# A change to a kernel

A Trainium2 kernel in raw Bass. Each change is traced through the code before it is run; then its result is given, and at the end why.

## The inputs

From the reference program:

~~~python
kernel_name = 'mk_adaln_ffn_d2_seqx_r8_590d56'
~~~

The reference program's inputs, by name, type and shape:

~~~text
x: float32 [16, 128, 256]
cond_2048: float32 [16, 256]
L0_cond_Wq: float32 [128, 128]
L0_cond_Wo: float32 [128, 128]
L0_ffn_lut: float32 [16]
L0_ffn_gate_idx: int32 [688, 256]
L0_ffn_up_idx: int32 [688, 256]
L0_ffn_down_idx: int32 [256, 688]
L1_cond_W_emb: float32 [256, 512]
L1_cond_b_emb: float32 [512]
L1_cond_g_norm: float32 [256]
L1_cond_W_qkv: float32 [256, 768]
L1_cond_g_q: float32 [16]
L1_cond_g_k: float32 [16]
L1_cond_W_out: float32 [256, 256]
L1_ffn_Wr: float32 [256, 4]
L1_ffn_br: float32 [4]
L1_ffn_Wg: float32 [4, 256, 1024]
L1_ffn_Wu: float32 [4, 256, 1024]
L1_ffn_Wd: float32 [4, 1024, 256]
~~~

## The kernel

This version passes the check below. Parts that the changes do not touch are left out, as marked.

~~~python
from contextlib import ExitStack
import numpy as np
import concourse.bass as bass
from concourse import mybir
F32 = mybir.dt.float32
BF16 = mybir.dt.bfloat16
I32 = mybir.dt.int32
ALU = mybir.AluOpType
ACT = mybir.ActivationFunctionType
AX = mybir.AxisListType
P = 128
B, D, T = 16, 128, 256
KT = T // P
H0, DK0 = 8, 16
PAIRS = H0 // 2
# ... lines 16 to 19 left out
LUT = 16
H1, DK1 = 16, 16
EPS = 1e-6
E, FF = 4, 1024
# ... lines 24 to 29 left out
REST = ROW - T
# ... lines 31 to 33 left out
LG = 8
LPC = 512 // (2 * LG)
LCOLS = LPC * LG
LUSED = 2 * GCOLS + MT * T
# ... lines 38 to 44 stand in the diff
NEWTON = 3
C_V = C_ROWS + SLOTS
C_G = C_V + 1
C_R = C_G + LG
C_T = C_R + P
C_BV = C_T + 1
C_N = C_BV + B
def constants():
    c = np.zeros((P, C_N), np.float32)
# ... lines 54 to 62 stand in the diff
    c[:, C_G:C_G + LG] = p[:, None] // LUT == np.arange(LG)
    c[:, C_R:C_R + P] = np.arange(P)
    c[:, C_T] = p
# ... lines 66 to 72 stand in the diff
        def sem(name):
            return ctx.enter_context(nc.semaphore(name))
        PA, PB, PC, PD = (ctx.enter_context(nc.psum_tensor(n, [P, 1024], F32)) for n in ("PA", "PB", "PC", "PD"))
        cst = sb("cst", [P, C_N])
        ident = cst[:, C_ID:C_ID + P]
        identb = sb("identb", [P, P], BF16)
        ones = sb("ones", [P, P])
        ck = sb("ck", [P, KT, B])
# ... lines 81 to 84 left out
        def f32(*shape):
            n = int(np.prod(shape))
            v = arena[:, at[0]:at[0] + n]
            at[0] += n
            return v
# ... lines 90 to 95 left out
        all_hi, all_lo = w_parts[:, 0:3 * HALF], w_parts[:, 3 * HALF:6 * HALF]
        (wg_hi, wu_hi, wd_hi), (wg_lo, wu_lo, wd_lo) = ([v[:, k * HALF:(k + 1) * HALF] for k in range(3)]
                                                        for v in (all_hi, all_lo))
# ... lines 99 to 105 stand in the diff
        at_w0 = at[0]
        w0t = bf(2, WCOLS).rearrange("p (h c) -> p h c", h=2)
        w0_hi, w0_lo = w0t[:, 0, :], w0t[:, 1, :]
        idx = arena[:, at_w0:at_w0 + WCOLS].bitcast(I32)
        idxb = arena[:, at_c:at_c + WCOLS // 2].bitcast(BF16)
        at_lookup = at[0]
        hot = bf(2, LHOT).rearrange("p (a c) -> p a c", a=2)
# ... lines 113 to 117 left out
        def w0(w, which, kt, m):
# ... lines 119 to 127 left out
        def part(shape, dt=F32):
            n = int(np.prod(shape[1:])) * (1 if dt == F32 else 2) // (1 if dt == F32 else 4)
            v = small[:, small_at[0]:small_at[0] + n]
            small_at[0] += n
            assert small_at[0] <= SMALL
            if dt != F32:
                v = v.bitcast(dt)
            names = "abcd"[:len(shape) - 1]
            if len(names) == 1:
                return v
            return v.rearrange(f"p ({' '.join(names)}) -> p {' '.join(names)}", **dict(zip(names, shape[1:])))
        wq1 = sb("wq1", [P, P])
        wq3 = sb("wq3", [P, PAIRS, 2, 4, 16])
# ... lines 141 to 152 stand in the diff
        mcol = part([P, KT, PAIRS, P], BF16)
        probs = sb("probs", [P, 4, 1024])
        vu = sb("vu", [P, 2, KT, H0, HS])
        cq = part([P, 2 * T])
        cn = part([P, T])
# ... lines 158 to 164 stand in the diff
        small_at[0] = 0
        wemb = sb("wemb", [P, KT, 2 * T])
        bemb = sb("bemb", [P, 4])
        gnorm = sb("gnorm", [P, KT])
        gcol = sb("gcol", [P, KT, B])
        scol = sb("scol", [P, KT, B])
        wqkv = sb("wqkv", [P, KT, 3 * T])
        gqk = sb("gqk", [P, 2, DK1])
        gg = sb("gg", [P, DK1])
        gb = sb("gb", [P, 1])
        w2 = sb("w2", [P, KT, T + E])
        w2T = sb("w2T", [P, KT, T])
        wr = sb("wr", [P, KT, E])
        br = sb("br", [P, E])
# ... lines 179 to 188 left out
        qk = part([P, 2, H1, DK1])
# ... lines 190 to 203 left out
        ex = sb("ex", [P, B, E])
# ... lines 205 to 209 left out
        first = sb("first", [P, E])
        place = sb("place", [P, B, E])
        slotf = sb("slotf", [P, B])
        slot = sb("slot", [P, B], I32)
        tef = sb("tef", [P, SLOTS])
        te = sb("te", [P, SLOTS], I32)
        pad = wst[0:1, 2, 0:REST]
# ... lines 217 to 223 left out
        asel = part([P, B, P], BF16)
        eq = part([P, B, SLOTS])
        gs, hh = probs[:, 0, :], probs[:, 1, :]
        hT_hi, hT_lo = (probs[:, 2, n * 512:(n + 1) * 512].bitcast(BF16) for n in range(2))
        xT_hi, xT_lo = (probs[:, 3, n * T:(n + 1) * T].bitcast(BF16).rearrange("p (n t) -> p n t", n=2) for n in range(2))
        yo = probs[:, 3, 512:1024].rearrange("p (n t) -> p n t", n=2)
        S = {}
# ... lines 231 to 239 stand in the diff
            "ssq", "rstd", "nwx", "xr", "xt3", "xnT", "qkv", "sq", "raw", "mean", "ms", "nw", "qkn", "qg", "h4", "l4",
            "qT", "qTe", "kTe", "s3", "e3", "v1", "c3", "cq1", "rd3", "on", "oT", "t3", "te3", "lg",
            "wst00", "wst10", "wst20", "wst01", "wst11", "wst21", "wsh0", "wsh1", "wsl0", "wsl1", "wsl2",
            "rv", "r", "rx", "rp", "te", "slot", "rows", "asel", "bsel", "inv", "tokn",
            "xld0", "xld1", "res0", "res1", "tT", "th", "tl", "gu", "gs", "uu", "hm", "hT", "hTh", "hTl", "y", "yo", "so0", "so1")
# ... lines 245 to 288 stand in the diff
            def keep_tokens(b):
                sp.wait_ge(S["te3"], b + 1)
                sp.dma_start(tok_x[bass.ds(b * P, P), :], rows[:, bass.ds(b, 1), 0:T].rearrange("p b t -> p (b t)")
                             ).then_inc(S["kept"], 16)
            def weight_pieces(u, par):
                for n in range(3):
                    if not (isinstance(u, int) and u < 2):
                        sp.wait_ge(S[f"wsl{n}"], u - 1)
                    sp.dma_start(wst[:, n, par * SUB:(par + 1) * SUB], w_all[:, bass.ds(u * PIECE + n * SUB, SUB)]
                                 ).then_inc(S[f"wst{n}{par}"], 16)
# ... lines 299 to 309 left out
            sp.wait_ge(S["rows"], 1)
            sp.dma_start(tok_r[0:TOK, T:REST].rearrange("(b p) t -> p b t", p=P), rows[:, :, 2 * T:ROW], allow_slow_non_contiguous=True).then_inc(S["wkept"], 16)
        @block.gpsimd
        def _(pool):
            nc.gpsimd.memset(ones[:], 1.0).then_inc(S["ones"], 1)
            nc.gpsimd.memset(wz[:], 0.0).then_inc(S["ones"], 1)
            nc.gpsimd.memset(pad, 0.0).then_inc(S["ones"], 1)
            def context_parts(b):
                pool.wait_ge(S["c"], b + 1)
                o = bass.ds(b * P, P)
                c32 = c_out.rearrange("p (k t) -> p k t", k=KT)
                nc.gpsimd.tensor_tensor(c_hi[:, :, o], c32, wz[:].unsqueeze(2).broadcast_to([P, KT, P]), ALU.add
# ... lines 322 to 375 stand in the diff
            pool.dma_start(tok_x[TOK:TOK + 1, :], pad[:, 0:T]).then_inc(S["pad"], 16)
            pool.dma_start(tok_r[TOK:TOK + 1, :], pad).then_inc(S["pad"], 16)
            pool.wait_ge(S["x1"], B)
            def weight_high(u, par):
                if not (isinstance(u, int) and u < 2):
                    pool.wait_ge(S["wsl2"], u - 1)
                o = bass.ds(u * PIECE, PIECE)
                pool.dma_start(all_hi[:, o], w_all[:, o]).then_inc(S[f"wsh{par}"], 16)
# ... lines 384 to 388 left out
            def gather_in(j):
                if j >= 2:
                    pool.wait_ge(S["tT"], j - 1)
                pool.indirect_dma_start(xin[:, j % 2, :], None, tok_x,
                                        bass.IndirectOffsetOnAxis(ap=tokn[:, j:j + 1], axis=0)).then_inc(S[f"xld{j % 2}"], 16)
            def gather_rest(j):
                if j >= 2:
                    pool.wait_ge(S["yo"], j - 1)
                pool.indirect_dma_start(xres[:, j % 2, :], None, tok_r,
                                        bass.IndirectOffsetOnAxis(ap=tokn[:, j:j + 1], axis=0)).then_inc(S[f"res{j % 2}"], 16)
# ... lines 399 to 403 left out
            pool.wait_ge(S["pad"], 32)
            pool.wait_ge(S["kept"], 16 * B)
# ... lines 406 to 408 left out
            pool.wait_ge(S["keep"], 16)
            pool.wait_ge(S["wkept"], 16)
# ... lines 411 to 419 left out
            for j in range(2):
                pool.wait_ge(S[f"so{j}"], 16 * ((SLOTS - j + 1) // 2))
        @block.scalar
# ... lines 423 to 445 stand in the diff
                    act.wait_ge(S["ctx"], b - 1)
                nc.scalar.copy(vu[:, par, :, :, 0:DK0], PD[:, 0:T].rearrange("p (k h d) -> p k h d", k=KT, h=H0)
                               ).then_inc(S["vu"], 1)
            def exps(b, c):
                unless_first(act, S["ctx"], b)
                for s in range(2):
                    act.wait_ge(S["st"], 8 * b + 2 * c + s + 1)
                    o = slice(s * 512, (s + 1) * 512)
                    nc.scalar.activation(probs[:, c, o], PC[:, o], ACT.Exp, scale=SCALE0).then_inc(S["ex"], 1)
            def context_out(b):
                act.wait_ge(S["wo"], b + 1)
                unless_first(act, S["cl"], b)
# ... lines 458 to 484 stand in the diff
                body(2 * u + 1, 1)
                body(2 * u + 2, 0)
            body(LAST, 1, after=False)
# ... lines 488 to 496 stand in the diff
            context_out(LAST)
            def sum_squares(b):
                act.wait_ge(S["x1"], b + 1)
                unless_first(act, S["ssq"], b)
                fixed()
                nc.scalar.activation(sqx[:].unsqueeze(1), rows[:, bass.ds(b, 1), T:2 * T], ACT.Square,
                                     scale=T ** -0.5, accum_out=ssq[:, bass.ds(b, 1)]).then_inc(S["ssq"], 1)
            def gate_chunk(c, before=True):
                for m in range(MT):
# ... lines 506 to 518 left out
                    nc.scalar.copy(h_hi[0:n, m, :], hf[0:n, m % 2, :]).then_inc(S["hh"], 1)
# ... lines 520 to 529 left out
            def modulated(b):
# ... lines 531 to 533 left out
                for kt in range(KT):
                    nc.scalar.activation(xnT[:, kt, :], PB[:, 512 + kt * P:512 + (kt + 1) * P], ACT.Identity,
                                         scale=gcol[:, kt, bass.ds(b, 1)], bias=scol[:, kt, bass.ds(b, 1)]).then_inc(S["xnT"], 1)
            def squares(b):
                act.wait_ge(S["qkv"], 2 * b + 1)
                unless_first(act, S["mean"], b)
                nc.scalar.activation(sq, PB[:, 0:512], ACT.Square, scale=DK1 ** -0.5).then_inc(S["sq"], 1)
                unless_first(act, S["qkn"], 2 * b)
                nc.scalar.copy(qk_raw.rearrange("p a h d -> p (a h d)"), PB[:, 0:512]).then_inc(S["raw"], 1)
# ... lines 543 to 548 left out
            def high_parts(b):
# ... lines 550 to 552 left out
                nc.scalar.copy(q4[:, :, 0:2, :], qk[:, 0].unsqueeze(2).broadcast_to([P, H1, 2, DK1])).then_inc(S["h4"], 1)
                act.wait_ge(S["qkn"], 2 * b + 2)
                nc.scalar.copy(k4[:, :, 0::2, :], qk[:, 1].unsqueeze(2).broadcast_to([P, H1, 2, DK1])).then_inc(S["h4"], 1)
# ... lines 556 to 605 left out
            nc.scalar.activation(ex[:], ex[:], ACT.Exp).then_inc(S["rx"], 1)
            def x_high(j, par):
                act.wait_ge(S["tT"], j + 1)
                nc.scalar.copy(xT_hi[:, par, :], PD[:, 0:T]).then_inc(S["th"], 1)
            def gate(j):
                act.wait_ge(S["gu"], j + 1)
                unless_first(act, S["hm"], j)
                nc.scalar.activation(gs, PA[:], ACT.Silu).then_inc(S["gs"], 1)
            def h_high(j):
                act.wait_ge(S["hT"], j + 1)
                unless_first(act, S["y"], j)
                nc.scalar.copy(hT_hi, PC[:]).then_inc(S["hTh"], 1)
# ... lines 618 to 633 left out
        @block.tensor
        def _(pe):
            mm = nc.tensor.matmul
# ... lines 637 to 653 stand in the diff
                pe.wait_ge(S[f"xs{par}"], 16 * (half + 1))
                unless_first(pe, S["cq"], b)
                for kt in range(KT):
# ... lines 657 to 664 stand in the diff
                    ins = mm(PB[:, s * 512 + qt * T:s * 512 + (qt + 1) * T],
                             qs[r, par, c * T + qt * P:c * T + (qt + 1) * P], ks[r, par, c * T:(c + 1) * T],
                             start=True, stop=True)
                ins.then_inc(S["sa"], 1)
# ... lines 669 to 674 stand in the diff
                    pr = 2 * pp + n
                    ins = mm(PC[:, s * 512 + n * T:s * 512 + (n + 1) * T],
# ... lines 677 to 702 stand in the diff
                for pr in range(PAIRS):
                    for qt in range(KT):
                        ins = pe.transpose(M[:, pr * T + qt * P:pr * T + (qt + 1) * P], mcol[:, qt, pr, :], identb[:])
# ... lines 706 to 714 stand in the diff
            for pr in range(PAIRS):
                project(0, 0, pr)
            for c in range(4):
# ... lines 718 to 739 stand in the diff
                body(2 * u + 1, 1, u)
                body(2 * u + 2, 0, u)
            body(LAST, 1, U - 1, after=False)
            for c in range(4):
                for s in range(2):
                    scores_T(LAST, 1, c, s)
# ... lines 746 to 756 stand in the diff
                pe.wait_ge(S["ex"], 8 * B)
                for m in range(4):
                    for kt in range(KT):
                        ins = mm(PC[:, m * B:(m + 1) * B], wemb[:, kt, m * P:(m + 1) * P], ck[:, kt, :],
# ... lines 761 to 768 left out
            pe.wait_ge(S["w0"], LCH)
            def chunk(c):
# ... lines 771 to 783 left out
                def down(m):
                    n = P if m < MT - 1 else MLAST
                    pe.wait_ge(S["hl"], MT * c + m + 1)
                    if m == 0 and isinstance(c, int):
                        pe.wait_ge(S["c"], B)
                        pe.wait_ge(S["gcol"], 4)
                        pe.wait_ge(S["w2"], 1)
# ... lines 791 to 809 left out
            pe.wait_ge(S["w2"], 1)
            pe.wait_ge(S["wqkv"], 16)
# ... lines 812 to 828 left out
            def turn(b):
                for n, (src, done) in enumerate(((q4, "qTe"), (k4, "kTe"))):
                    pe.wait_ge(S["l4"], 2 * b + n + 1)
                    unless_first(pe, S[done], b)
                    bank = PC[:, n * 512:(n + 1) * 512].bitcast(BF16)
# ... lines 834 to 837 left out
            def scores1(b, c):
# ... lines 839 to 841 left out
                for s in range(2):
                    r = slice(64 * s, 64 * s + 64)
                    for n in range(4):
                        pr = 4 * c + n
# ... lines 846 to 906 left out
            def tile_in(j, half, par):
                pe.wait_ge(S[f"xld{par}"], 16 * (half + 1))
# ... lines 909 to 962 left out
            down(SLOTS - 1, expert_of(SLOTS - 1))
        @block.vector
# ... lines 965 to 975 stand in the diff
            dve.wait_ge(S["cst"], 16)
# ... lines 977 to 1001 stand in the diff
                        dve.wait_ge(S["sa"], 8 * b + 2 * c + s + 1)
                        if c == s == 0:
                            unless_first(dve, S["mc"], 3 * b)
                        v.tensor_reduce(nmax[:, c, s, :], PB[:, s * 512:(s + 1) * 512].rearrange("p (a k) -> p a k", k=T),
                                        AX.X, ALU.max, negate=True).then_inc(S["max"], 1)
                        if before and 2 * c + s < 3:
                            normalise(b - 2, 2 * c + s + 1)
                dve.wait_ge(S["max"], 8 * b + 8)
                unless_first(dve, S["mt"], b)
                cols = mcol.rearrange("p q r (s m) -> p r s q m", s=2)
                v.tensor_copy(cols[:, :, :, :, 48], nmax[:]).then_inc(S["mc"], 1)
                dve.wait_ge(S["mc"], 3 * b + 1)
                v.tensor_tensor(cols[:, :, :, :, 49], nmax[:], cols[:, :, :, :, 48], ALU.subtract).then_inc(S["mc"], 1)
                v.tensor_copy(mcol[:, :, :, 50::64].rearrange("p q r s -> p q (r s)"),
                              nbig[:, :, bass.ds(b, 1)].broadcast_to([P, KT, 2 * PAIRS])).then_inc(S["mc"], 1)
            def add_max(b, par):
                dve.wait_ge(S["mt"], b + 1)
                v.tensor_tensor(qs[:, par, :], PD[:, 512:1024].bitcast(BF16), qs[:, par, :], ALU.add).then_inc(S["q2"], 1)
            def normalise(b, step):
                if step == 0:
                    dve.wait_ge(S["ctx"], b + 1)
                    v.transpose(cq, PD[:, 0:2 * T]).then_inc(S["cq"], 1)
                elif step == 1:
                    dve.wait_ge(S["cq"], b + 1)
                    v.reciprocal(rden[:], cq.rearrange("p (n d) -> p n d", d=HS)[:, :, DK0]).then_inc(S["rd"], 1)
                elif step == 2:
                    dve.wait_ge(S["rd"], b + 1)
                    v.tensor_tensor(cn.rearrange("p (n s d) -> p s n d", s=2, d=DK0),
                                    cq.rearrange("p (s n d) -> p s n d", s=2, d=HS)[:, :, :, 0:DK0],
                                    rden[:].rearrange("p (s n) -> p s n", s=2).unsqueeze(3).broadcast_to([P, 2, T // HS, DK0]),
                                    ALU.mult).then_inc(S["cn"], 1)
                else:
                    dve.wait_ge(S["cn"], b + 1)
                    unless_first(dve, S["wo"], b)
                    v.transpose(cT, cn).then_inc(S["ct"], 1)
            def body(i, par, half, before=True, after=True):
# ... lines 1038 to 1051 stand in the diff
            body(2, 0, 1)
            with dve.Fori(1, U - 1) as u:
                body(2 * u + 1, 1, u)
                body(2 * u + 2, 0, u + 1)
            body(LAST, 1, U - 1, after=False)
# ... lines 1057 to 1062 left out
            dve.wait_ge(S["small3"], 16 * 9)
# ... lines 1064 to 1068 left out
            v.tensor_tensor(gg[:], gqk[:, 0], gqk[:, 1], ALU.mult).then_inc(S["gg"], 1)
# ... lines 1070 to 1072 left out
            v.tensor_scalar(gb[:], gb[:], -(DK1 ** 0.5), None, ALU.mult).then_inc(S["gb"], 1)
            dve.wait_ge(S["emb"], 1)
            for kt in range(KT):
                v.tensor_scalar(gcol[:, kt, :], PC[:, kt * B:(kt + 1) * B], bemb[:, kt:kt + 1], 1.0, ALU.add, ALU.add
                                ).then_inc(S["gcol"], 1)
                v.tensor_scalar(scol[:, kt, :], PC[:, (KT + kt) * B:(KT + kt + 1) * B], bemb[:, KT + kt:KT + kt + 1], None,
                                ALU.add).then_inc(S["gcol"], 1)
            dve.wait_ge(S["gcol"], 4)
            for kt in range(KT):
                v.tensor_scalar(gcol[:, kt, :], gcol[:, kt, :], gnorm[:, kt:kt + 1], None, ALU.mult).then_inc(S["gcol"], 1)
            dve.wait_ge(S["w2r"], 1)
            v.tensor_copy(w2[:, :, T:T + E], PC[:, 512:512 + KT * E].rearrange("p (k e) -> p k e", k=KT)).then_inc(S["w2"], 1)
            dve.wait_ge(S["gcol"], 6)
            def hidden_chunk(c):
                for m in range(MT):
# ... lines 1088 to 1094 left out
                    v.tensor_tensor(hf[0:n, m % 2, :], PB[0:n, (m % 2) * 512:(m % 2 + 1) * 512], sil[0:n, m % 2, :],
                                    ALU.mult).then_inc(S["hf"], 1)
                    dve.wait_ge(S["hh"], k + 1)
                    v.tensor_tensor(h_lo[0:n, m, :], hf[0:n, m % 2, :], h_hi[0:n, m, :], ALU.subtract).then_inc(S["hl"], 1)
                dve.wait_ge(S["dn"], MT * c + MT)
                for t in range(TPC):
                    b = TPC * c + t
                    v.tensor_tensor(rows[:, bass.ds(b, 1), T:2 * T],
                                    (PC, PD)[t // 2][:, (t % 2) * 512:(t % 2) * 512 + T].unsqueeze(1),
                                    xall[:, bass.ds(b, 1), :], ALU.add).then_inc(S["x1"], 1)
# ... lines 1105 to 1320 left out
            def hidden(j):
# ... lines 1322 to 1324 left out
                v.tensor_tensor(hh, PB[:], gs, ALU.mult).then_inc(S["hm"], 1)
            def h_low(j):
                dve.wait_ge(S["hTh"], j + 1)
                unless_first(dve, S["y"], j)
                v.tensor_tensor(hT_lo, PC[:], hT_hi, ALU.subtract).then_inc(S["hTl"], 1)
            def result(j, par, half, back):
                dve.wait_ge(S["y"], j + 1)
                dve.wait_ge(S[f"res{par}"], 16 * half + 16)
                if back:
                    dve.wait_ge(S[f"so{par}"], 16 * half)
                v.scalar_tensor_tensor(out=yo[:, par, :], in0=PD[:, 512:512 + T], scalar=xres[:, par, T:T + 1],
                                       in1=xres[:, par, 0:T], op0=ALU.mult, op1=ALU.add).then_inc(S["yo"], 1)
# ... lines 1337 to 1354 left out
def kernel(x, cond_2048, L0_cond_Wq, L0_cond_Wo, L0_ffn_lut, L0_ffn_gate_idx, L0_ffn_up_idx, L0_ffn_down_idx,
# ... lines 1356 to 1366 left out
    arrays = {
        "x": x, "cond": cond_2048, "condT": np.asarray(cond_2048).T.reshape(KT, P, B).transpose(1, 0, 2),
        "consts": constants(), "wqT": np.asarray(L0_cond_Wq).T, "woT": np.asarray(L0_cond_Wo).T,
        "lut": np.tile(np.asarray(L0_ffn_lut), LG).reshape(P, 1),
# ... lines 1371 to 1376 left out
        "w_all": np.concatenate([by_rows(np.asarray(L1_ffn_Wg).reshape(E * T, FF)),
                                 by_rows(np.asarray(L1_ffn_Wu).reshape(E * T, FF)),
                                 by_rows(np.asarray(L1_ffn_Wd).reshape(E * FF, T))], axis=1),
    }
    arrays = {f"in_{k}": np.ascontiguousarray(a) for k, a in arrays.items()}
    nc = bacc.Bacc("TRN2", target_bir_lowering=False, num_devices=1)
    args = [nc.dram_tensor(k, a.shape, mybir.dt.from_np(a.dtype), kind="ExternalInput").ap() for k, a in arrays.items()]
    out = nc.dram_tensor("out", (TOK, T), F32, kind="ExternalOutput").ap()
# ... lines 1385 to 1390 stand in the diff
~~~

## The check

Each version is built for the chip and then run in the instruction-level simulator with its race detector on. The run must end, and the outputs must be finite and agree with the reference within bounds. A version can fail by a data race, a semaphore race, a deadlock, NaN or inf, wrong values, a read of memory that it has not written, or a refusal by the build. The simulator fills memory that was never written with NaN and refuses most reads of bytes that still belong to an earlier tile.

## Change 1, to the kernel above

~~~diff
--- before.py
+++ after.py
@@ -38,7 +38,7 @@
 LCH = -(-LUSED // LCOLS)
 WCOLS = LCH * LCOLS
 LHOT = LPC * P
-C_ID, C_TRI, C_SQ, C_SK, C_EV, C_ROWS = 0, P, 2 * P, 2 * P + 1, 2 * P + 2, 2 * P + 3
+C_ID, C_TRI, C_EV, C_ROWS = 0, P, 2 * P, 2 * P + 1
 HS = 32
 GROUP = P // HS
 RSQRT = 0x5f3759df
@@ -54,9 +54,7 @@
     p = np.arange(P)
     c[:, C_ID:C_ID + P] = np.eye(P)
     c[:, C_TRI:C_TRI + P] = p[:, None] < p[None, :]
-    slot, r = p % 64 // 16, p % 64
-    c[:, C_SQ] = np.where((slot == 2) | (r == 50), -1, 0)
-    c[:, C_SK] = np.where(slot == 1, -1, np.where((r == 48) | (r == 49), 1, 0))
+    r = p % 64
     c[:, C_EV] = (r == 48) | (r == 49)
     c[:, C_ROWS:C_ROWS + SLOTS] = np.arange(SLOTS)
     c[:, C_V] = p % LUT
@@ -66,7 +64,7 @@
     c[:, C_BV:C_BV + B] = P * (np.arange(B) - B)
     return c
 def program(nc, x, cond, condT, consts, wqT, woT, lut, idx_all, w_emb, b_emb, g_norm, w_qkv, g_q, g_k,
-            w_out, w_outT, w_r, b_r, w_all, out, tok_x, tok_r, idx_low):
+            w_out, w_outT, w_r, b_r, w_all, out, tok_x, tok_r, idx_low, absent_d):
     with ExitStack() as ctx:
         def sb(name, shape, dt=F32):
             return ctx.enter_context(nc.sbuf_tensor(name, shape, dt))
@@ -99,7 +97,7 @@
         PIECE = 3 * HALF // B
         SUB = PIECE // 3
         xall = f32(B, T).rearrange("p (b t) -> p b t", b=B)
-        mk = f32(B, T).rearrange("p (b t) -> p b t", b=B)
+        mk = f32(2, T).rearrange("p (b t) -> p b t", b=2)
         at_c = at[0]
         c_hi = bf(KT, TOK).rearrange("p (k t) -> p k t", k=KT)
         c_lo = bf(KT, TOK).rearrange("p (k t) -> p k t", k=KT)
@@ -141,12 +139,10 @@
         wo1 = sb("wo1", [P, P])
         lutc = sb("lutc", [P, 2])
         lutw = sb("lutw", [P, 2, LG], BF16)
-        absent_row = sb("absent_row", [1, P], BF16)
         nbig = sb("nbig", [P, KT, B])
         xs = part([P, 2, T])
         xm = part([P, 2, T])
-        absent = part([P, 2, T], BF16)
-        A = part([P, PAIRS * T], BF16)
+        low = part([P, PAIRS * T], BF16)
         qs = part([P, 2, PAIRS * T], BF16)
         ks = part([P, 2, PAIRS * T], BF16)
         nmax = sb("nmax", [P, PAIRS, 2, KT])
@@ -158,7 +154,8 @@
         wst = sb("wst", [P, 3, FF])
         rden = sb("rden", [P, 2 * T // HS])
         cT = wst[:, 2, ROW:ROW + T]
-        q32 = wst[:, 0, :]
+        present = wst[0:B, 0, 0:T]
+        absent = wst[0:B, 0, T:T + T // 2].bitcast(BF16)
         c_out = wst[:, 1, FF - T:FF]
         sil = wst[:, 0, :].rearrange("p (n t) -> p n t", n=2)
         hf = wst[:, 1, :].rearrange("p (n t) -> p n t", n=2)
@@ -231,9 +228,9 @@
         def new(*names):
             for n in names:
                 S[n] = sem("s_" + n)
-        new("x", "mk", "x_rest", "mk_rest", "cst", "ck", "wq", "lut", "small3", "wqkv", "idx", "idxc", "idxs", "hot0", "hot1", "pad", "keep", "kept", "wkept", "ones", "init", "wq3", "kprep",
+        new("x", "x_mid", "x_rest", "mk0", "mk1", "cond", "absent", "absd", "wo1", "cst", "ck", "wq", "lut", "small3", "wqkv", "idx", "idxc", "idxs", "hot0", "hot1", "pad", "keep", "kept", "wkept", "ones", "init", "wq3", "kprep",
             "lutl", "lutw", "onehot", "lmm", "w0",
-            "xm", "xs0", "xs1", "absent", "pq", "a", "q32", "qk", "kh", "kk", "sa", "max", "mc", "mt", "q2", "st", "ex", "v", "vu", "ctx", "cq", "rd", "cn", "ct",
+            "xm", "xs0", "xs1", "pq", "qa", "ka", "lo", "pt0", "pt1", "pm", "sa", "max", "mc", "mt", "q2", "st", "ex", "v", "vu", "ctx", "cq", "rd", "cn", "ct",
             "wo", "c", "ch", "cl",
             "g", "sil", "u", "hf", "hh", "hl", "dn", "x1",
             "w2a", "w2r", "w2", "emb", "gcol", "gg", "gb", "gmx",
@@ -245,44 +242,61 @@
         def unless_first(engine, semaphore, count):
             if not (isinstance(count, int) and count <= 0):
                 engine.wait_ge(semaphore, count)
+        def hot_rows(c):
+            return idx_low[:, bass.ds(c * LHOT, LHOT)].unsqueeze(1).broadcast_to([LG, LUT, LHOT])
         block = ctx.enter_context(nc.Block())
         LAST = B - 1
         U = B // 2
         @block.sync
         def _(sp):
-            first, rest = slice(0, 2), slice(2, B)
-            masks = cond.rearrange("(o b) t -> o b t", o=1).broadcast_to([P, B, T])
-            sp.dma_start(xall[:, first], x[first].rearrange("b d t -> d b t")).then_inc(S["x"], 16)
-            sp.dma_start(mk[:, first], masks[:, first]).then_inc(S["mk"], 16)
+            def load_x(b, par):
+                sp.dma_start(xs[:, par, :], x[bass.ds(b, 1)].rearrange("b d t -> d (b t)")).then_inc(S[f"xs{par}"], 16)
+            def load_mask(b, par):
+                if not (isinstance(b, int) and b < 2):
+                    sp.wait_ge(S["xm"], b - 1)
+                sp.dma_start(mk[:, par, :], cond[bass.ds(b, 1), :].broadcast_to([P, T])).then_inc(S[f"mk{par}"], 16)
+            def patch(b, par, h):
+                sp.wait_ge(S["lo"], 2 * b + h + 1)
+                sp.wait_ge(S["ka"], 2 * b + h + 1)
+                o = slice(h * 512, (h + 1) * 512)
+                for t, r in ((qs, 32), (ks, 16)):
+                    for s in range(2):
+                        rr = slice(64 * s + r, 64 * s + r + 16)
+                        sp.dma_start(t[rr, par, o], low[rr, o]).then_inc(S[f"pt{h}"], 16)
+            def patches(b, par):
+                patch(b, par, 0)
+                patch(b, par, 1)
+                for s in range(2):
+                    r = 64 * s + 50
+                    sp.dma_start(ks[r:r + 1, par, :].rearrange("p (r t) -> p r t", t=T),
+                                 absent_d[bass.ds(b, 1), :].unsqueeze(1).broadcast_to([1, PAIRS, T])).then_inc(S["pm"], 16)
+            def load_next(i, par, mask=True):
+                sp.wait_ge(S["v"], i)
+                load_x(i + 1, 1 - par)
+                if mask:
+                    load_mask(i + 3, 1 - par)
+                patches(i + 1, 1 - par)
+            sp.dma_start(xall[:, 0:2], x[0:2].rearrange("b d t -> d b t")).then_inc(S["x"], 16)
+            load_mask(0, 0)
             sp.dma_start(wq1[:], wqT).then_inc(S["wq"], 16)
             sp.dma_start(cst[:], consts).then_inc(S["cst"], 16)
-            sp.dma_start(idx, idx_all.rearrange("g (v c) -> (g v) c", v=LUT)).then_inc(S["idx"], 16)
-            sp.dma_start(wo1[:], woT).then_inc(S["wq"], 16)
-            sp.dma_start(xall[:, rest], x[rest].rearrange("b d t -> d b t")).then_inc(S["x_rest"], 16)
-            sp.dma_start(mk[:, rest], masks[:, rest]).then_inc(S["mk_rest"], 16)
-            def load_x(b, par):
-                sp.dma_start(xs[:, par, :], x[bass.ds(b, 1)].rearrange("b d t -> d (b t)")).then_inc(S[f"xs{par}"], 16)
-            def load_hot(i, par):
-                if not (isinstance(i, int) and i < 2):
-                    sp.wait_ge(S["lmm"], i - 1)
-                sp.dma_start(hot[:, par, :], idx_low[:, bass.ds(i * LHOT, LHOT)].unsqueeze(1).broadcast_to([LG, LUT, LHOT])
-                             ).then_inc(S[f"hot{par}"], 16)
-            def load_next(i, par):
-                sp.wait_ge(S["v"], i)
-                load_x(i + 1, 1 - par)
-                load_hot(i + 1, 1 - par)
+            load_mask(1, 1)
+            sp.dma_start(present, cond).then_inc(S["cond"], 16)
             load_x(0, 0)
             load_x(1, 1)
-            sp.wait_ge(S["idxc"], 1)
-            sp.dma_start(idx_low.rearrange("g (v c) -> (g v) c", v=LUT), idxb).then_inc(S["idxs"], 16)
-            sp.wait_ge(S["idxs"], 16)
-            load_hot(0, 0)
-            load_hot(1, 1)
-            with sp.Fori(1, U) as u:
+            sp.dma_start(xall[:, 2:4], x[2:4].rearrange("b d t -> d b t")).then_inc(S["x_mid"], 16)
+            sp.wait_ge(S["absent"], 1)
+            sp.dma_start(absent_d, absent).then_inc(S["absd"], 16)
+            load_mask(2, 0)
+            load_mask(3, 1)
+            sp.wait_ge(S["absd"], 16)
+            patches(0, 0)
+            patches(1, 1)
+            with sp.Fori(1, U - 1) as u:
                 load_next(2 * u - 1, 1)
                 load_next(2 * u, 0)
-            for i in range(B, LCH):
-                load_hot(i, i % 2)
+            load_next(LAST - 2, 1, mask=False)
+            load_next(LAST - 1, 0, mask=False)
             sp.wait_ge(S["x1"], B)
             sp.wait_ge(S["pad"], 32)
             sp.dma_start(tok_r[0:TOK, 0:T].rearrange("(b p) t -> p b t", p=P), rows[:, :, T:2 * T]).then_inc(S["keep"], 16)
@@ -322,54 +336,46 @@
                                         ).then_inc(S["ch"], 1)
                 pool.wait_ge(S["ch"], b + 1)
                 nc.gpsimd.tensor_tensor(c_lo[:, :, o], c32, c_hi[:, :, o], ALU.subtract).then_inc(S["cl"], 1)
-            def projected(b, par):
-                nc.gpsimd.tensor_tensor(xm[:, par, :].unsqueeze(1), xall[:, bass.ds(b, 1), :], mk[:, bass.ds(b, 1), :],
+            def projected(b, par, half):
+                pool.wait_ge(S[f"mk{par}"], 16 * half + 16)
+                nc.gpsimd.tensor_tensor(xm[:, par, :].unsqueeze(1), xall[:, bass.ds(b, 1), :], mk[:, par, :].unsqueeze(1),
                                         ALU.mult).then_inc(S["xm"], 1)
-                nc.gpsimd.tensor_tensor(absent[0:1, par, :].unsqueeze(1), ones[0:1, 0:1].unsqueeze(1).broadcast_to([1, 1, T]),
-                                        mk[0:1, bass.ds(b, 1), :], ALU.subtract).then_inc(S["xm"], 1)
-            def keys(b, par, n):
-                if n == 0 and not (isinstance(b, int) and b < 2):
-                    pool.wait_ge(S["st"], 8 * (b - 1))
-                o = slice(n * 512, (n + 1) * 512)
-                pool.wait_ge(S["a"], 2 * b + n + 1)
-                nc.gpsimd.tensor_tensor(ks[:, par, o], A[:, o], cst[:, C_SK:C_SK + 1].broadcast_to([P, 512]), ALU.mult
-                                        ).then_inc(S["kh"], 1)
-                pool.wait_ge(S["q32"], 2 * b + n + 1)
-                pool.wait_ge(S["kh"], 2 * b + n + 1)
-                nc.gpsimd.tensor_tensor(ks[:, par, o], ks[:, par, o], q32[:, o], ALU.add).then_inc(S["kk"], 1)
-            def body(i, par, before=True, after=2):
-                if after >= 2:
+            def body(i, par, half, before=True, after=True):
+                if after:
                     pool.wait_ge(S["pq"], 2 * i + 2)
-                    projected(i + 2, par)
-                if after >= 1:
-                    keys(i + 1, 1 - par, 0)
+                    projected(i + 2, par, half)
                 if before:
                     context_parts(i - 2)
-                if after >= 1:
-                    keys(i + 1, 1 - par, 1)
-            pool.wait_ge(S["ones"], 3)
             pool.wait_ge(S["x"], 16)
-            pool.wait_ge(S["mk"], 16)
-            projected(0, 0)
+            projected(0, 0, 0)
+            projected(1, 1, 0)
             nc.gpsimd.memset(vu[:], 1.0).then_inc(S["ones"], 1)
-            projected(1, 1)
-            pool.wait_ge(S["cst"], 16)
-            keys(0, 0, 0)
-            keys(0, 0, 1)
+            pool.wait_ge(S["idx"], 16)
+            nc.gpsimd.tensor_copy(idxb, idx).then_inc(S["idxc"], 1)
+            pool.wait_ge(S["idxc"], 1)
+            pool.dma_start(idx_low.rearrange("g (v c) -> (g v) c", v=LUT), idxb).then_inc(S["idxs"], 16)
+            pool.wait_ge(S["idxs"], 16)
+            for c in range(2):
+                pool.dma_start(hot[:, c, :], hot_rows(c)).then_inc(S[f"hot{c}"], 16)
+            pool.wait_ge(S["x_mid"], 16)
+            pool.wait_ge(S["pq"], 2)
+            projected(2, 0, 1)
+            body(1, 1, 1, before=False)
+            for dst, src in ((wemb[:], w_emb.rearrange("(k p) n -> p k n", p=P)), (bemb[:], b_emb), (gnorm[:], g_norm),
+                             (gqk[:, 0, :], g_q.broadcast_to([P, DK1])), (gqk[:, 1, :], g_k.broadcast_to([P, DK1])),
+                             (w2[:, :, 0:T], w_out.rearrange("(k p) n -> p k n", p=P)),
+                             (w2T[:], w_outT.rearrange("(k p) n -> p k n", p=P)),
+                             (wr[:], w_r.rearrange("(k p) n -> p k n", p=P)), (br[:], b_r.broadcast_to([P, E]))):
+                pool.dma_start(dst, src).then_inc(S["small3"], 16)
+            pool.dma_start(wqkv[:], w_qkv.rearrange("(k p) n -> p k n", p=P)).then_inc(S["wqkv"], 16)
             pool.wait_ge(S["x_rest"], 16)
-            pool.wait_ge(S["mk_rest"], 16)
-            projected(2, 0)
-            keys(1, 1, 0)
-            keys(1, 1, 1)
-            body(1, 1, before=False)
-            pool.wait_ge(S["idxs"], 16)
-            body(2, 0)
+            body(2, 0, 2)
             with pool.Fori(1, U - 2) as u:
-                body(2 * u + 1, 1)
-                body(2 * u + 2, 0)
-            body(LAST - 2, 1)
-            body(LAST - 1, 0, after=1)
-            body(LAST, 1, after=0)
+                body(2 * u + 1, 1, u + 1)
+                body(2 * u + 2, 0, u + 2)
+            body(LAST - 2, 1, U - 1)
+            body(LAST - 1, 0, 0, after=False)
+            body(LAST, 1, 0, after=False)
             context_parts(LAST - 1)
             context_parts(LAST)
             pool.wait_ge(S["ones"], 4)
@@ -423,23 +429,19 @@
         def _(act):
             act.dma_start(ck[:], condT).then_inc(S["ck"], 16)
             act.dma_start(lutc[:, 0:1], lut).then_inc(S["lut"], 16)
-            for dst, src in ((wemb[:], w_emb.rearrange("(k p) n -> p k n", p=P)), (bemb[:], b_emb), (gnorm[:], g_norm),
-                             (gqk[:, 0, :], g_q.broadcast_to([P, DK1])), (gqk[:, 1, :], g_k.broadcast_to([P, DK1])),
-                             (w2[:, :, 0:T], w_out.rearrange("(k p) n -> p k n", p=P)),
-                             (w2T[:], w_outT.rearrange("(k p) n -> p k n", p=P)),
-                             (wr[:], w_r.rearrange("(k p) n -> p k n", p=P)), (br[:], b_r.broadcast_to([P, E]))):
-                act.dma_start(dst, src).then_inc(S["small3"], 16)
-            act.dma_start(wqkv[:], w_qkv.rearrange("(k p) n -> p k n", p=P)).then_inc(S["wqkv"], 16)
+            act.dma_start(idx, idx_all.rearrange("g (v c) -> (g v) c", v=LUT)).then_inc(S["idx"], 16)
+            act.dma_start(wo1[:], woT).then_inc(S["wo1"], 16)
+            act.dma_start(xall[:, 4:B], x[4:B].rearrange("b d t -> d b t")).then_inc(S["x_rest"], 16)
             def fixed():
                 act.wait_ge(S["cst"], 16)
             fixed()
-            def round_q(b, n):
-                o = slice(n * 512, (n + 1) * 512)
-                act.wait_ge(S["pq"], 2 * b + n + 1)
-                unless_first(act, S["qk"], 2 * b)
-                unless_first(act, S["kk"], 2 * b)
-                nc.scalar.activation(A[:, o], PA[:, 0:512], ACT.Identity, bias=cst[:, C_EV:C_EV + 1]).then_inc(S["a"], 1)
-                nc.scalar.copy(q32[:, o], PA[:, 0:512]).then_inc(S["q32"], 1)
+            def stacks(b, par, h):
+                o = slice(h * 512, (h + 1) * 512)
+                act.wait_ge(S["pq"], 2 * b + h + 1)
+                if not (isinstance(b, int) and b < 2):
+                    act.wait_ge(S["st"], 8 * (b - 1))
+                nc.scalar.copy(qs[:, par, o], PA[:, o]).then_inc(S["qa"], 1)
+                nc.scalar.activation(ks[:, par, o], PA[:, o], ACT.Identity, bias=cst[:, C_EV:C_EV + 1]).then_inc(S["ka"], 1)
             def values(b, par):
                 act.wait_ge(S["v"], b + 1)
                 if not (isinstance(b, int) and b < 2):
@@ -458,27 +460,27 @@
                 nc.scalar.copy(c_out, PD[:, 512:512 + T]).then_inc(S["c"], 1)
             def looked_up(c):
                 act.wait_ge(S["lmm"], c + 1)
-                nc.scalar.copy(w0t[:, :, bass.ds(c * LCOLS, LCOLS)], PA[:, 512:1024].rearrange("p (h c) -> p h c", h=2)
+                nc.scalar.copy(w0t[:, :, bass.ds(c * LCOLS, LCOLS)], PD[:, 512:1024].rearrange("p (h c) -> p h c", h=2)
                                ).then_inc(S["w0"], 1)
-            act.wait_ge(S["idx"], 16)
-            nc.scalar.copy(idxb, idx).then_inc(S["idxc"], 1)
+            def load_hot(c, par):
+                act.dma_start(hot[:, par, :], hot_rows(c)).then_inc(S[f"hot{par}"], 16)
+            for b in range(2):
+                for h in range(2):
+                    stacks(b, b, h)
             act.wait_ge(S["ones"], 4)
-            for b in range(2):
-                for n in range(2):
-                    round_q(b, n)
             def body(i, par, before=True, after=True):
                 exps(i - 1, 0)
                 values(i - 1, 1 - par)
                 exps(i - 1, 1)
-                if after:
-                    round_q(i + 1, 0)
+                looked_up(i - 1)
+                load_hot(i + 1, 1 - par)
                 exps(i - 1, 2)
                 if before:
                     context_out(i - 2)
                 exps(i - 1, 3)
                 if after:
-                    round_q(i + 1, 1)
-                looked_up(i - 1)
+                    stacks(i + 1, 1 - par, 0)
+                    stacks(i + 1, 1 - par, 1)
             body(1, 1, before=False)
             body(2, 0)
             with act.Fori(1, U - 1) as u:
@@ -488,9 +490,9 @@
             exps(LAST, 0)
             values(LAST, 1)
             exps(LAST, 1)
+            looked_up(LAST)
+            exps(LAST, 2)
             context_out(LAST - 1)
-            looked_up(B - 1)
-            exps(LAST, 2)
             exps(LAST, 3)
             for c in range(B, LCH):
                 looked_up(c)
@@ -637,17 +639,14 @@
             pe.wait_ge(S["wq3"], 4)
             pe.wait_ge(S["cst"], 16)
             pe.wait_ge(S["init"], 2)
-            pe.wait_ge(S["absent"], 2)
-            pe.wait_ge(S["ones"], 4)
-            pe.wait_ge(S["wq"], 32)
+            pe.wait_ge(S["wq"], 16)
             def project(b, par, pr):
                 if pr == 0:
-                    pe.wait_ge(S["xm"], 2 * b + 2)
+                    pe.wait_ge(S["xm"], b + 1)
                 if pr % 2 == 0:
-                    unless_first(pe, S["q32"], 2 * b + pr // 2)
-                o = slice(pr % 2 * T, (pr % 2 + 1) * T)
-                mm(PA[:, o], wq3[:, pr].rearrange("p a b c -> p (a b c)"), xm[:, par, :], start=True, stop=False)
-                ins = mm(PA[:, o], absent_row[:], absent[0:1, par, :], start=False, stop=True)
+                    unless_first(pe, S["lo"], 2 * b + pr // 2 - 1)
+                    unless_first(pe, S["ka"], 2 * b + pr // 2 - 1)
+                ins = mm(PA[:, pr * T:(pr + 1) * T], wq3[:, pr].rearrange("p a b c -> p (a b c)"), xm[:, par, :], start=True, stop=True)
                 if pr % 2:
                     ins.then_inc(S["pq"], 1)
             def project_v(b, par, half):
@@ -657,8 +656,7 @@
                     ins = mm(PD[:, kt * P:(kt + 1) * P], xs[:, par, kt * P:(kt + 1) * P], wq1[:], start=True, stop=True)
                 ins.then_inc(S["v"], 1)
             def scores(b, par, c, s):
-                pe.wait_ge(S["qk"], 2 * b + 1 + c // 2)
-                pe.wait_ge(S["kk"], 2 * b + 1 + c // 2)
+                pe.wait_ge(S[f"pt{c // 2}"], 64 * b + 64)
                 unless_first(pe, S["max"], 8 * b + 2 * c + s - 1)
                 r = slice(64 * s, 64 * s + 64)
                 for qt in range(KT):
@@ -669,6 +667,7 @@
             def scores_T(b, par, c, s):
                 pp, kt = c // KT, c % KT
                 pe.wait_ge(S["q2"], b + 1)
+                pe.wait_ge(S["pm"], 32 * b + 32)
                 unless_first(pe, S["ex"], 8 * b + 2 * c + s - 1)
                 r = slice(64 * s, 64 * s + 64)
                 for n in range(2):
@@ -677,26 +676,29 @@
                              ks[r, par, pr * T + kt * P:pr * T + (kt + 1) * P], qs[r, par, pr * T:(pr + 1) * T],
                              start=True, stop=True)
                 ins.then_inc(S["st"], 1)
-            def contexts(b, par):
+            def contexts(b, par, s):
                 pe.wait_ge(S["vu"], b + 1)
                 pe.wait_ge(S["ex"], 8 * b + 8)
-                for s in range(2):
-                    for kt in range(KT):
-                        for pr in range(PAIRS):
-                            o = s * 512 + (pr % 2) * T
-                            ins = mm(PD[pr * HS:(pr + 1) * HS, s * T:(s + 1) * T], vu[:, par, kt, 2 * pr + s, :],
-                                     probs[:, (pr // 2) * KT + kt, o:o + T], start=(kt == 0), stop=(kt == KT - 1))
-                ins.then_inc(S["ctx"], 1)
+                for kt in range(KT):
+                    for pr in range(PAIRS):
+                        o = s * 512 + (pr % 2) * T
+                        ins = mm(PD[pr * HS:(pr + 1) * HS, s * T:(s + 1) * T], vu[:, par, kt, 2 * pr + s, :],
+                                 probs[:, (pr // 2) * KT + kt, o:o + T], start=(kt == 0), stop=(kt == KT - 1))
+                if s == 1:
+                    ins.then_inc(S["ctx"], 1)
             def look_up(c, par):
                 pe.wait_ge(S["onehot"], c + 1)
-                unless_first(pe, S["w0"], c)
-                bank = PA[:, 512:1024].rearrange("p (h c) -> p h c", h=2)
+                pe.wait_ge(S["q2"], min(c + 1, B) if isinstance(c, int) else c + 1)
+                if isinstance(c, int) and c >= B:
+                    pe.wait_ge(S["c"], LAST)
+                bank = PD[:, 512:1024].rearrange("p (h c) -> p h c", h=2)
                 for j in range(LPC):
                     ins = mm(bank[:, :, j * LG:(j + 1) * LG], hot[:, par, j * P:(j + 1) * P],
                              lutw[:].rearrange("p h g -> p (h g)"), start=True, stop=True)
                 ins.then_inc(S["lmm"], 1)
             def max_rows(b):
                 pe.wait_ge(S["mc"], 3 * b + 3)
+                unless_first(pe, S["w0"], b)
                 if not (isinstance(b, int) and b < 2):
                     pe.wait_ge(S["c"], b - 1)
                 M = PD[:, 512:1024].bitcast(BF16)
@@ -706,9 +708,7 @@
                 ins.then_inc(S["mt"], 1)
             def outputs0(b):
                 pe.wait_ge(S["ct"], b + 1)
-                pe.wait_ge(S["q2"], min(b + 2, B) if isinstance(b, int) else b + 2)
-                if isinstance(b, int) and b == LAST:
-                    pe.wait_ge(S["c"], LAST)
+                pe.wait_ge(S["w0"], LCH if isinstance(b, int) and b == LAST else b + 2)
                 for qt in range(KT):
                     ins = mm(PD[:, 512 + qt * P:512 + (qt + 1) * P], cT[:, qt * P:(qt + 1) * P], wo1[:], start=True, stop=True)
                 ins.then_inc(S["wo"], 1)
@@ -718,22 +718,27 @@
                 for s in range(2):
                     scores(0, 0, c, s)
                 project(1, 1, c)
+            pe.wait_ge(S["init"], 2)
             max_rows(0)
+            pe.wait_ge(S["ones"], 4)
             def body(i, par, half, before=True, after=True):
                 for c in range(4):
                     for s in range(2):
                         scores(i, par, c, s)
                         scores_T(i - 1, 1 - par, c, s)
-                    if after:
-                        project(i + 1, 1 - par, c)
                     if c == 0:
                         project_v(i - 1, 1 - par, half)
                     if c == 1:
                         look_up(i - 1, 1 - par)
                     if c == 2 and before:
                         outputs0(i - 2)
+                    if c >= 2 and after:
+                        project(i + 1, 1 - par, 2 * c - 4)
+                        project(i + 1, 1 - par, 2 * c - 3)
+                contexts(i - 1, 1 - par, 0)
                 max_rows(i)
-                contexts(i - 1, 1 - par)
+                contexts(i - 1, 1 - par, 1)
+            pe.wait_ge(S["wo1"], 16)
             body(1, 1, 0, before=False)
             body(2, 0, 0)
             with pe.Fori(1, U - 1) as u:
@@ -746,11 +751,12 @@
                 if c == 0:
                     project_v(LAST, 1, U - 1)
                 if c == 1:
+                    look_up(LAST, 1)
                     outputs0(LAST - 1)
-                    look_up(B - 1, (B - 1) % 2)
             for c in range(B, LCH):
                 look_up(c, c % 2)
-            contexts(LAST, 1)
+            contexts(LAST, 1, 0)
+            contexts(LAST, 1, 1)
             def norm_and_router():
                 pe.wait_ge(S["small3"], 16 * 9)
                 pe.wait_ge(S["ck"], 16)
@@ -965,11 +971,8 @@
         def _(dve):
             v = nc.vector
             v.memset(wq3[:], 0.0).then_inc(S["wq3"], 1)
-            v.memset(absent_row[:], 0.0).then_inc(S["absent"], 1)
             v.memset(mcol, 0.0).then_inc(S["init"], 1)
-            dve.wait_ge(S["absent"], 1)
-            v.memset(absent_row[:, 50::64], 1.0).then_inc(S["absent"], 1)
-            dve.wait_ge(S["wq"], 32)
+            dve.wait_ge(S["wq"], 16)
             dve.wait_ge(S["wq3"], 1)
             for s in range(3):
                 v.tensor_copy(wq3[:, :, :, s, :], wq1[:].rearrange("p (r a d) -> p r a d", r=PAIRS, a=2)).then_inc(S["wq3"], 1)
@@ -977,25 +980,25 @@
             v.tensor_copy(identb[:], ident).then_inc(S["init"], 1)
             dve.wait_ge(S["ck"], 16)
             v.tensor_scalar(nbig[:], ck[:], -NEG, None, ALU.mult).then_inc(S["kprep"], 1)
-            dve.wait_ge(S["lut"], 16)
-            v.tensor_copy(lutw[:, 0, 0:1], lutc[:, 0:1]).then_inc(S["lutl"], 1)
-            dve.wait_ge(S["lutl"], 1)
-            v.tensor_tensor(lutc[:, 1:2], lutc[:, 0:1], lutw[:, 0, 0:1], ALU.subtract).then_inc(S["lutl"], 1)
-            dve.wait_ge(S["lutl"], 2)
-            for h in range(2):
-                v.tensor_scalar(lutw[:, h, :], cst[:, C_G:C_G + LG], lutc[:, h:h + 1], None, ALU.mult).then_inc(S["lutw"], 1)
-            dve.wait_ge(S["kprep"], 1)
+            dve.wait_ge(S["cond"], 16)
+            v.tensor_scalar(absent, present, -1.0, 1.0, ALU.mult, ALU.add).then_inc(S["absent"], 1)
+            def table():
+                dve.wait_ge(S["lut"], 16)
+                v.tensor_copy(lutw[:, 0, 0:1], lutc[:, 0:1]).then_inc(S["lutl"], 1)
+                dve.wait_ge(S["lutl"], 1)
+                v.tensor_tensor(lutc[:, 1:2], lutc[:, 0:1], lutw[:, 0, 0:1], ALU.subtract).then_inc(S["lutl"], 1)
+                dve.wait_ge(S["lutl"], 2)
+                for h in range(2):
+                    v.tensor_scalar(lutw[:, h, :], cst[:, C_G:C_G + LG], lutc[:, h:h + 1], None, ALU.mult
+                                    ).then_inc(S["lutw"], 1)
             def one_hot(c, par, half):
                 dve.wait_ge(S[f"hot{par}"], 16 * half + 16)
                 v.tensor_scalar(hot[:, par, :], hot[:, par, :], cst[:, C_V:C_V + 1], None, ALU.is_equal).then_inc(S["onehot"], 1)
-            def stack(b, par):
-                if not (isinstance(b, int) and b < 2):
-                    dve.wait_ge(S["st"], 8 * (b - 1))
-                for n in range(2):
-                    dve.wait_ge(S["q32"], 2 * b + n + 1)
-                    o = slice(n * 512, (n + 1) * 512)
-                    v.scalar_tensor_tensor(out=qs[:, par, o], in0=A[:, o], scalar=cst[:, C_SQ:C_SQ + 1], in1=q32[:, o],
-                                           op0=ALU.mult, op1=ALU.add).then_inc(S["qk"], 1)
+            def lows(b, par, h):
+                dve.wait_ge(S["qa"], 2 * b + h + 1)
+                unless_first(dve, S[f"pt{h}"], 64 * b)
+                o = slice(h * 512, (h + 1) * 512)
+                v.tensor_tensor(low[:, o], PA[:, o], qs[:, par, o], ALU.subtract).then_inc(S["lo"], 1)
             def maxima(b, before=False):
                 for c in range(4):
                     for s in range(2):
@@ -1038,14 +1041,20 @@
                 if before:
                     normalise(i - 2, 0)
                 maxima(i, before)
+                if after:
+                    lows(i + 1, 1 - par, 0)
                 one_hot(i, par, half)
-                if after:
-                    stack(i + 1, 1 - par)
                 add_max(i, par)
-            stack(0, 0)
+                if after:
+                    lows(i + 1, 1 - par, 1)
+            dve.wait_ge(S["kprep"], 1)
+            lows(0, 0, 0)
+            lows(0, 0, 1)
             maxima(0)
-            stack(1, 1)
+            table()
+            lows(1, 1, 0)
             add_max(0, 0)
+            lows(1, 1, 1)
             dve.wait_ge(S["lutw"], 2)
             one_hot(0, 0, 0)
             body(1, 1, 0, before=False)
@@ -1385,6 +1394,7 @@
     tok_x = nc.dram_tensor("tok_x", (TOK + 1, T), F32, kind="Internal").ap()
     tok_r = nc.dram_tensor("tok_r", (TOK + 1, REST), F32, kind="Internal").ap()
     idx_low = nc.dram_tensor("idx_low", (LG, WCOLS // LG * P), BF16, kind="Internal").ap()
-    program(nc, *args, out, tok_x, tok_r, idx_low)
+    absent_d = nc.dram_tensor("absent_d", (B, T), BF16, kind="Internal").ap()
+    program(nc, *args, out, tok_x, tok_r, idx_low, absent_d)
     got = run_bass_kernel_spmd(nc, [arrays], core_ids=[0]).results[0]["out"]
     return got.reshape(B, D, T)
~~~

### Trace

1. The diff, in order.
 - Constants: `C_SQ` and `C_SK` go; `C_EV` stays at 2P.
 - `absent_d`, a DRAM tensor of (B, T) BF16, is added.
 - `mk` shrinks to two slots. `absent_row` and `A` go and `low` takes A's size; `present` and `absent` are views of `wst`.
 - New semaphores: `mk0/1`, `cond`, `absent`, `absd`, `wo1`, `qa`, `ka`, `lo`, `pt0/1`, `pm`, `x_mid`.
 - SP: x and mask loads, plus `patch` and `patches`, which copy rows from `low` and `absent_d` into `qs` and `ks`.
 - Pool: only masked products, the idx conversion, the first hot loads and the small loads.
 - ACT: `stacks` replaces `round_q`; `looked_up` reads PD bank 1; hot loads are issued here.
 - PE: `project` uses all of PA; `scores` waits on `pt`, `scores_T` on `pm`; `look_up` moves to PD; contexts are split.
 - DVE: `absent`, `table` and `lows` are added; `stack` goes.

2. Is `absent` written before it is used? SP puts `present` into `wst[0:B, 0, 0:T]` with `cond` +16. DVE waits for `cond` 16 and writes `absent` beside it. SP waits for `absent` 1, stores to `absent_d`, and waits for `absd` 16 before any `patches`. Ranges 0:256 and 256:384 are disjoint. Closed.

3. Does the mask double buffer hold? `load_mask(2, 0)` waits for `xm` 1, so product 0 has finished with slot 0. `load_mask(3, 1)` waits for `xm` 2. `projected(2, 0, 1)` waits for `mk0` 32. In the loop, `load_mask(i + 3)` waits for `xm` i + 2. Each parity reload follows the read of the previous load, which waited for its full count. Closed.

4. Can startup deadlock? `project(0)` needs `xm` 1 and gives `pq` 1 and 2. ACT `stacks(0)` gives `qa` and `ka`; DVE `lows(0)` gives `lo` 1 and 2; SP then issues `patch(0, 0, 0)` and `patch(0, 0, 1)`. Each half has four DMAs, 64 increments. `scores(0)` waits for `pt0` 64 and `pt1` 64. `project(1, 1, 0)` waits for `lo` 1 and `ka` 1; pair 2 waits for 2 of each. `maxima(0)` then allows `lows(1)`. No cycle appears in these first trips.

5. Can `pt` counts mix batches? `lows(1, 1, 0)` waits for `pt0` 64 before giving `lo` 3, and `patch(1, 1, 0)` waits for `lo` 3. Batch 1 cannot increment `pt0` until batch 0's 64 have arrived. The middle trip b=7 has the gate 448, the last trip b=15 the gate 960; both match. `low` is also protected from overwrite by the same wait.

6. Do `ks` writers respect old readers? `stacks(b)` waits for `st` 8(b-1), meaning all transposed scores through b-2 are complete, before overwriting that parity. For b=2 the value is 8. `patches(b, par)` follows `ka` for both halves, so the row 50 DMAs come after the ACT writes. Closed for the earlier tile.

7. Which reads of the current tile meet the row 50 writes? After both halves have been issued, SP issues two DMAs to `ks[r:r + 1, par, :]`, with r = 50 and 114, covering all 1024 columns, and increments `pm`. Their reader is expected to be `scores_T`, which waits for `pm` 32b + 32.
 `scores`, however, uses `r = slice(64 * s, 64 * s + 64)` and reads `ks[r, par, c * T:(c + 1) * T]`. That is partitions 0-63 and 64-127, including 50 and 114. Its waits are now only `pt{c // 2}` and, after the first ones, `max`.

8. Does anything indirectly order them? For b=0, c=0, s=0, PE waits for `pt0` 64. That count comes from the four row copies of half 0. Meanwhile SP is waiting for `lo` 2 and `ka` 2, then issues half 1 and the two `pm` DMAs. Nothing on SP waits for `scores(0)`. Even at c=2, `pt1` 64 speaks only for half 1's copies; the `pm` DMAs are later on the same queue and carry another semaphore. PE's first `pm` wait is in `scores_T(0)` inside `body(1)`, after all eight `scores(0)` groups. The read of `ks[50, 0, 0:256]` and the DMA write of those bytes are therefore unordered in both directions. The middle trip b=7 has the same structure: `scores(7)` precedes the wait for `pm` 256. So does b=15.

9. Would the values be harmed? `wq3` columns 48 to 63 of each half stay zero, so `qs` row 50 is zero until `add_max`. With either the old or the new finite `ks` value, the product is zero. Numerically benign, but still a conflicting access pair, which a race detector reports without looking at the product.

10. Is PA shared safely? `stacks` first copies PA bank h into `qs` and increments `qa`, then reads the same bank again for `ks`. `lows` waits for `qa`, not for `ka`, and reads `PA[:, o]` on DVE. For b=0, h=0, the second ACT read and the DVE read can overlap on bank 0 in all quadrants. The Trainium skill's PSUM page counts ScalarE and VectorE reads of one bank and quadrant at once as a collision, reads against reads included. Whether the simulator models that pair is not shown, but the missing order is real.

11. Can `pm` be met by different increments? `pm` has 32 per batch. `lows(1)` depends on `pt`, not on `pm`, so SP can issue batch 1's `pm` DMAs while batch 0's are still in flight. PE's wait for 32 might be filled by one DMA of each batch. The skill's DMA page warns of exactly two in-flight DMAs sharing one semaphore, and gives no completion order on a queue. This is a second fault, met in batch 1.

12. The PD bank 1 rotation: `max_rows(0)`, `add_max` giving `q2` 1, `look_up(0)`, `looked_up` giving `w0` 1, then `max_rows(1)` only after the first context trip's scores, with `w0` 1. `outputs0(0)` waits for `w0` 2; `max_rows(2)` comes later, with its own wait. At the end `look_up(16)` waits for `c` 15, and `outputs0(15)` for `w0` `LCH`. Context matmuls use bank 0. Closed.

13. Weighing: the row 50 write against `scores(0)` arises in the first batch and has no ordering line on any schedule; the PA double read arises beside it. The `pm` ambiguity comes later. All other checked waits hold. The forecast is a reported data race first, with the `pm` semaphore race as the alternative.

Verdict before the run: it fails with a data race (chance of passing: 9 in 100).

### Result

The version failed with a data race.

~~~text
PsumBankConflict: PSUM bank conflict (core 0): DVE READ(PA) and the earlier Activation READ(PA) both use PSUM bank 0, partitions 0-31, and nothing orders them: the earlier instruction is Activation instruction #7 and engine DVE is only synchronized with Activation instructions through #6.
Prior Instruction I-770 : ACT Activation out=[dt.bfloat16@small_set+5120:[[10496, 128], [1, 512]]] in=[dt.float32@PA_set:[[1024, 128], [1, 512]], dt.float32@cst_set+256:[[430, 128], [1, 1]], 1, 0] func=ActivationFunctionType.Identity  update:S[s_ka]++1
Current Instruction I-5682 : DVE TensorTensor wait:S[s_qa]>=1 out=[dt.bfloat16@small_set+2048:[[10496, 128], [1, 512]]] in=[dt.float32@PA_set:[[1024, 128], [1, 512]], dt.bfloat16@small_set+3072:[[10496, 128], [1, 512]]] op=AluOpType.subtract  update:S[s_lo]++1
~~~

## Trying a fix

Step 10 found it: the message's Activation #7, updating `s_ka`, still reads PA bank 0 when `lows` passes `s_qa` 1. DVE must wait for `ka`. Steps 7, 8 and 11 need `scores` to wait for `pm`, which also separates the batches' increments.

~~~diff
--- before.py
+++ after.py
@@ -658,4 +658,5 @@
             def scores(b, par, c, s):
                 pe.wait_ge(S[f"pt{c // 2}"], 64 * b + 64)
+                pe.wait_ge(S["pm"], 32 * b + 32)
                 unless_first(pe, S["max"], 8 * b + 2 * c + s - 1)
                 r = slice(64 * s, 64 * s + 64)
@@ -997,4 +998,5 @@
             def lows(b, par, h):
                 dve.wait_ge(S["qa"], 2 * b + h + 1)
+                dve.wait_ge(S["ka"], 2 * b + h + 1)
                 unless_first(dve, S[f"pt{h}"], 64 * b)
                 o = slice(h * 512, (h + 1) * 512)
~~~

`ka` follows both ACT reads of the bank. With `pm` 32b + 32 ahead of `scores`, `maxima(b)` and hence the next batch's first `lo` follow the complete row 50 writes. The new risk is a deadlock, since `scores(b)` now needs both halves of `lows(b)`; these need only `max_rows(b - 1)` and earlier work, so no cycle appears. An unprinted tail line could still hide another fault. Chance of passing: 72 in 100.

The patched version stopped with an error in the simulator.

~~~text
RuntimeError: Attempt to update semaphore #118 s_hot0 but it's being used by a software dma
~~~

### A second try, on top of the first

The first fault no longer shows; another that it hid does. The simulator refuses an update of `s_hot0`, semaphore #118, because a software DMA uses it. Change 1 gave `hot0` and `hot1` two kinds of issuer. Pool's `for c in range(2)` starts the first two loads, which the Trainium skill's DMA page classes as software-generated; ACT's `load_hot(c, par)` starts all later ones, generated in hardware. `body(1, 1, before=False)` calls `load_hot(2, 0)`, whose increment falls on `hot0`, already used by Pool's chunk 0. `hot1` meets the same mix at chunk 3. Each needs one kind of issuer. ACT can issue chunks 0 and 1 after waiting for `idxs` 16, leaving the counts in `one_hot` unchanged. No other printed semaphore mixes the two kinds.

~~~diff
--- before.py
+++ after.py
@@ -356,6 +356,4 @@
             pool.dma_start(idx_low.rearrange("g (v c) -> (g v) c", v=LUT), idxb).then_inc(S["idxs"], 16)
             pool.wait_ge(S["idxs"], 16)
-            for c in range(2):
-                pool.dma_start(hot[:, c, :], hot_rows(c)).then_inc(S[f"hot{c}"], 16)
             pool.wait_ge(S["x_mid"], 16)
             pool.wait_ge(S["pq"], 2)
@@ -468,4 +466,7 @@
                 for h in range(2):
                     stacks(b, b, h)
+            act.wait_ge(S["idxs"], 16)
+            for c in range(2):
+                load_hot(c, c)
             act.wait_ge(S["ones"], 4)
             def body(i, par, before=True, after=True):
~~~

Every printed increment of `hot0` and `hot1` now comes from ACT, still 16 per load. ACT's new wait needs only Pool's conversion and store of the indices, which depend on the early `idx` load and the first products, so it closes no cycle. `one_hot(0)` still waits for `hot0` 16. Pool keeps its own `idxs` wait before `c_hi` can reuse the bytes. A later fault in the loops or the tail remains possible. Chance of passing: 75 in 100.

The patched version passed the check.

The pass bears out the new order and the `hot` move together. It tests no hunk alone, so the `pm` wait is not proven, and the patched version was not run on a chip. The patch cures both reported faults. It gives up Pool's issue of the first `hot` loads, and half 0's `scores` can no longer start before half 1's copies have been issued. Swapping the two ACT instructions in `stacks` would also order `lows`.

## Why change 1 failed

The rule that decides the first message is on the skill's PSUM page: two engines may not use one bank and quadrant together, reads against reads included. Before the change DVE stayed off PA here: `stack` read `A` and `q32`, which ACT had copied into SBUF, and waited for `q32`. PE's wait on `ka` in `project` protects PA against overwriting and does nothing for DVE.

The second rule comes from the simulator's refusal: a semaphore that a software DMA uses takes no update from the other kind of issuer. Before the change SP issued every `hot` load. ACT issues chunk 2's load only after `looked_up(0)`, hence after `one_hot(0)` has seen `hot0` 16, so the two loads' counts do not mix; no run shows whether a chip would be harmed by the two kinds of issuer.

A chip would be harmed by the first fault too when the reads overlap (not run): the page measures ScalarE-read with VectorE-read raising `PSUM_COLLISION`, with mostly wrong data for colliding readers.

The trace in hindsight. Step 10 holds the cause of the first message; the result settles its doubt whether the simulator models this pair. Step 13 misranks it: the PA double read does not merely stand beside the row 50 race but comes before it, since `lows(0, 0, 0)` must finish before `lo` 1, the `low` copies and `pt0` 64, hence before `scores(0)`.

Step 1 notes hot loads on Pool and on ACT, but no step compares who increments `hot0` and `hot1`; that was the second fault.

Step 1, "`C_EV` stays at 2P": it was 2P + 2 and becomes 2P. Step 1, "Pool: only masked products", omits `context_parts(i - 2)`, which remains. Step 1 also lists `absent` among the new semaphores, but the old `new(...)` call already had that name; only its use changes.

The row 50 race of steps 7 and 8 and the `pm` mixing of step 11 follow from the code, but no message names them. In the patched version `scores` waits for `pm`, which closes both: the next batch's first `lo` comes after all of `scores(b)`.

To carry over. When one engine accesses a PSUM bank twice under separate semaphores, check that another engine's access to the same bank and quadrants is ordered against both, even if all of them only read. When a DMA moves to another engine, check that every DMA on its semaphore still has the same kind of issuer.
